# Trimming padded node columns from the attention layers (maximum and sums) and the graph-convolution layer

A Trainium2 kernel in raw Bass, reviewed for correctness before it was run.

## The reference

~~~python
import numpy as np
import jax
import jax.numpy as jnp
def _softmax(x, axis=-1):
    return jax.nn.softmax(x, axis=axis)
def _gelu(x):
    return jax.nn.gelu(x, approximate=True)
def _silu(x):
    return jax.nn.silu(x)
def _sigmoid(x):
    return jax.nn.sigmoid(x)
def _layernorm(x, axis=-1, eps=1e-05):
    m = jnp.mean(x, axis=axis, keepdims=True)
    v = jnp.var(x, axis=axis, keepdims=True)
    return (x - m) / jnp.sqrt(v + eps)
def _scatter_add(tgt, idx, src, axis=0):
    return tgt.at[idx].add(src)
def _segment_sum(src, seg, n):
    return jax.ops.segment_sum(src, seg, n)
kernel_name = 'mk_gnn_preln_d4_gnn_r32_75fcd3'
def setup_inputs(seed: int=0):
    np.random.seed(seed)
    _w = jnp.asarray
    def _rec_inputs():
        import jax
        import jax.numpy as jnp
        _gk = jax.random.key(seed)
        x = -0.000202 + 1 * jax.random.normal(jax.random.fold_in(_gk, 1), (3125, 128), jnp.float32)
        src = jax.random.randint(jax.random.fold_in(_gk, 2), (100000,), 0, 3125, jnp.int32)
        dst = jnp.minimum((3125 * jax.random.uniform(jax.random.fold_in(_gk, 3), (100000,)) ** 2.0).astype(jnp.int32), 99999)
        _o = jnp.argsort(dst, stable=True)
        src = src[_o]
        dst = dst[_o]
        edge_type_16 = jax.random.randint(jax.random.fold_in(_gk, 13), (100000,), 0, 16, jnp.int32)
        edge_weight = 0.00171547 + 0.999346 * jax.random.normal(jax.random.fold_in(_gk, 14), (100000,), jnp.float32)
        return (x, src, dst, edge_type_16, edge_weight)
    x, src, dst, edge_type_16, edge_weight = _rec_inputs()
    def _L0_gnn_setup():
        import jax, jax.numpy as jnp
        import numpy as np
        N = 50000
        E = 20000
        D = 128
        key = jax.random.key(seed)
        k1, k2, k3, k4 = jax.random.split(key, 4)
        feat = jax.random.normal(k1, (N, D), dtype=jnp.float32)
        edge_weight = jax.random.normal(k2, (E,), dtype=jnp.float32)
        src = jax.random.randint(k3, (E,), 0, N)
        dst = jax.random.randint(k4, (E,), 0, N)
        beta = jnp.ones((1,), dtype=jnp.float32)
        eps = jnp.zeros((1,), dtype=jnp.float32)
        return {'feat': feat, 'edge_weight': edge_weight, 'src': src, 'dst': dst, 'beta': beta, 'eps': eps}
    _L0_gnn_all = _L0_gnn_setup()
    _L0_gnn_in = {k: v for k, v in _L0_gnn_all.items() if k in ('beta', 'eps')}
    del _L0_gnn_all
    def _L1_gnn_setup():
        import jax, jax.numpy as jnp
        import numpy as np
        N_NODES = 3125
        N_EDGES = 50000
        D_FEAT = 128
        HEADS = 4
        C_OUT = 32
        NEG_SLOPE = 0.2
        def _glorot(key, shape):
            fan = shape[0] + shape[-1]
            s = jnp.sqrt(6.0 / fan)
            return jax.random.uniform(key, shape, jnp.float32, -s, s)
        def gat_layer(x, W, att_src, att_dst, bias, src, dst, n):
            H, C = att_src.shape
            h = (x @ W).reshape(n, H, C)
            a_src = jnp.einsum('nhc,hc->nh', h, att_src)
            a_dst = jnp.einsum('nhc,hc->nh', h, att_dst)
            e = jax.nn.leaky_relu(a_src[src] + a_dst[dst], NEG_SLOPE)
            m = jax.ops.segment_max(e, dst, num_segments=n)
            ex = jnp.exp(e - m[dst])
            denom = jax.ops.segment_sum(ex, dst, num_segments=n)
            alpha = ex / denom[dst]
            out = jax.ops.segment_sum(alpha[:, :, None] * h[src], dst, num_segments=n)
            return out.reshape(n, H * C) + bias
        key = jax.random.key(seed)
        ks = jax.random.split(key, 10)
        x = jax.random.normal(ks[0], (N_NODES, D_FEAT), jnp.float32)
        src = jax.random.randint(ks[1], (N_EDGES,), 0, N_NODES)
        off = jax.random.randint(ks[2], (N_EDGES,), 1, N_NODES)
        dst = (src + off) % N_NODES
        edge_index = jnp.stack([src, dst]).astype(jnp.int64)
        HC = HEADS * C_OUT
        params = dict(W1=_glorot(ks[3], (D_FEAT, HC)), att_src1=_glorot(ks[4], (HEADS, C_OUT)), att_dst1=_glorot(ks[5], (HEADS, C_OUT)), b1=jnp.zeros((HC,), jnp.float32), W2=_glorot(ks[6], (HC, HC)), att_src2=_glorot(ks[7], (HEADS, C_OUT)), att_dst2=_glorot(ks[8], (HEADS, C_OUT)), b2=jnp.zeros((HC,), jnp.float32))
        return dict(x=x, edge_index=edge_index, **params)
    _L1_gnn_all = _L1_gnn_setup()
    _L1_gnn_in = {k: v for k, v in _L1_gnn_all.items() if k in ('W1', 'att_src1', 'att_dst1', 'b1', 'W2', 'att_src2', 'att_dst2', 'b2')}
    del _L1_gnn_all
    def _L2_gnn_setup():
        import jax, jax.numpy as jnp
        import numpy as np
        N, D, E, L = (50000, 128, 50000, 3)
        EPS = 1e-05
        key = jax.random.key(seed)
        ks = jax.random.split(key, 6)
        x = jax.random.normal(ks[0], (N, D), dtype=jnp.float32)
        edge_index = jax.random.randint(ks[1], (2, E), 0, N, dtype=jnp.int64)
        edge_weight = jax.random.uniform(ks[2], (E,), dtype=jnp.float32)
        W = jax.random.normal(ks[3], (L, D, D), dtype=jnp.float32) * 0.05
        b = jnp.zeros((L, D), dtype=jnp.float32)
        gamma = jnp.ones((L, D), dtype=jnp.float32)
        beta = jnp.zeros((L, D), dtype=jnp.float32)
        return {'x': x, 'edge_index': edge_index, 'edge_weight': edge_weight, 'W': W, 'b': b, 'gamma': gamma, 'beta': beta}
    _L2_gnn_all = _L2_gnn_setup()
    _L2_gnn_in = {k: v for k, v in _L2_gnn_all.items() if k in ('W', 'b', 'gamma', 'beta')}
    del _L2_gnn_all
    def _L3_gnn_setup():
        import jax, jax.numpy as jnp
        import numpy as np
        N_NODES = 50000
        N_EDGES = 25000
        D_IN = 128
        D_HID = 128
        N_RELS = 16
        key = jax.random.key(seed)
        ks = jax.random.split(key, 7)
        node_feats = jax.random.normal(ks[0], (N_NODES, D_IN), dtype=jnp.float32)
        src = jax.random.randint(ks[1], (N_EDGES,), 0, N_NODES, dtype=jnp.int32)
        dst = jax.random.randint(ks[2], (N_EDGES,), 0, N_NODES, dtype=jnp.int32)
        edge_types = jax.random.randint(ks[3], (N_EDGES,), 0, N_RELS, dtype=jnp.int32)
        rel_weights = jax.random.normal(ks[4], (N_RELS, D_IN, D_HID), dtype=jnp.float32) / np.sqrt(D_IN)
        w_lin = jax.random.normal(ks[5], (D_IN, D_HID), dtype=jnp.float32) / np.sqrt(D_IN)
        b_lin = jax.random.normal(ks[6], (D_HID,), dtype=jnp.float32) * 0.01
        return {'node_feats': node_feats, 'src': src, 'dst': dst, 'edge_types': edge_types, 'rel_weights': rel_weights, 'w_lin': w_lin, 'b_lin': b_lin}
    _L3_gnn_all = _L3_gnn_setup()
    _L3_gnn_in = {k: v for k, v in _L3_gnn_all.items() if k in ('rel_weights', 'w_lin', 'b_lin')}
    del _L3_gnn_all
    return {'x': x, 'src': src, 'dst': dst, 'edge_type_16': edge_type_16, 'edge_weight': edge_weight, 'L0_gnn_beta': _L0_gnn_in['beta'], 'L0_gnn_eps': _L0_gnn_in['eps'], 'L1_gnn_W1': _L1_gnn_in['W1'], 'L1_gnn_att_src1': _L1_gnn_in['att_src1'], 'L1_gnn_att_dst1': _L1_gnn_in['att_dst1'], 'L1_gnn_b1': _L1_gnn_in['b1'], 'L1_gnn_W2': _L1_gnn_in['W2'], 'L1_gnn_att_src2': _L1_gnn_in['att_src2'], 'L1_gnn_att_dst2': _L1_gnn_in['att_dst2'], 'L1_gnn_b2': _L1_gnn_in['b2'], 'L2_gnn_W': _L2_gnn_in['W'], 'L2_gnn_b': _L2_gnn_in['b'], 'L2_gnn_gamma': _L2_gnn_in['gamma'], 'L2_gnn_beta': _L2_gnn_in['beta'], 'L3_gnn_rel_weights': _L3_gnn_in['rel_weights'], 'L3_gnn_w_lin': _L3_gnn_in['w_lin'], 'L3_gnn_b_lin': _L3_gnn_in['b_lin']}
def reference(x, src, dst, edge_type_16, edge_weight, L0_gnn_beta, L0_gnn_eps, L1_gnn_W1, L1_gnn_att_src1, L1_gnn_att_dst1, L1_gnn_b1, L1_gnn_W2, L1_gnn_att_src2, L1_gnn_att_dst2, L1_gnn_b2, L2_gnn_W, L2_gnn_b, L2_gnn_gamma, L2_gnn_beta, L3_gnn_rel_weights, L3_gnn_w_lin, L3_gnn_b_lin):
    import jax
    import jax.numpy as jnp
    def _L0_gnn_ref(feat, edge_weight, src, dst, beta, eps):
        import jax, jax.numpy as jnp
        import numpy as np
        N = 50000
        E = 20000
        D = 128
        n = feat.shape[0]
        norm = jnp.linalg.norm(feat, axis=-1, keepdims=True)
        norm_h = feat / jnp.maximum(norm, 1e-12)
        e = beta[0] * edge_weight
        seg_max = jax.ops.segment_max(e, src, num_segments=n)
        ex = jnp.exp(e - seg_max[src])
        seg_sum = jax.ops.segment_sum(ex, src, num_segments=n)
        p = ex / seg_sum[src]
        msg = norm_h[src] * p[:, None]
        h = jax.ops.segment_sum(msg, dst, num_segments=n)
        return (1.0 + eps[0]) * feat + h
    def _L1_gnn_ref(x, edge_index, W1, att_src1, att_dst1, b1, W2, att_src2, att_dst2, b2):
        import jax, jax.numpy as jnp
        import numpy as np
        N_NODES = 3125
        N_EDGES = 50000
        D_FEAT = 128
        HEADS = 4
        C_OUT = 32
        NEG_SLOPE = 0.2
        def _glorot(key, shape):
            fan = shape[0] + shape[-1]
            s = jnp.sqrt(6.0 / fan)
            return jax.random.uniform(key, shape, jnp.float32, -s, s)
        def gat_layer(x, W, att_src, att_dst, bias, src, dst, n):
            H, C = att_src.shape
            h = (x @ W).reshape(n, H, C)
            a_src = jnp.einsum('nhc,hc->nh', h, att_src)
            a_dst = jnp.einsum('nhc,hc->nh', h, att_dst)
            e = jax.nn.leaky_relu(a_src[src] + a_dst[dst], NEG_SLOPE)
            m = jax.ops.segment_max(e, dst, num_segments=n)
            ex = jnp.exp(e - m[dst])
            denom = jax.ops.segment_sum(ex, dst, num_segments=n)
            alpha = ex / denom[dst]
            out = jax.ops.segment_sum(alpha[:, :, None] * h[src], dst, num_segments=n)
            return out.reshape(n, H * C) + bias
        n = x.shape[0]
        loop = jnp.arange(n, dtype=edge_index.dtype)
        src = jnp.concatenate([edge_index[0], loop])
        dst = jnp.concatenate([edge_index[1], loop])
        h = gat_layer(x, W1, att_src1, att_dst1, b1, src, dst, n)
        h = jax.nn.elu(h)
        h = gat_layer(h, W2, att_src2, att_dst2, b2, src, dst, n)
        h = jax.nn.elu(h)
        return h
    def _L2_gnn_ref(x, edge_index, edge_weight, W, b, gamma, beta):
        import jax, jax.numpy as jnp
        import numpy as np
        N, D, E, L = (50000, 128, 50000, 3)
        EPS = 1e-05
        src, dst = (edge_index[0], edge_index[1])
        n = x.shape[0]
        deg = jax.ops.segment_sum(edge_weight, dst, num_segments=n)
        deg_safe = jnp.where(deg > 0, deg, 1.0)
        dinv = jnp.where(deg > 0, jax.lax.rsqrt(deg_safe), 0.0)
        norm = dinv[src] * edge_weight * dinv[dst]
        h = x
        h_last = None
        for l in range(W.shape[0]):
            xl = h @ W[l]
            msgs = norm[:, None] * xl[src]
            agg = jax.ops.segment_sum(msgs, dst, num_segments=n) + b[l]
            hr = agg if h_last is None else agg + h_last
            h_last = hr
            mean = hr.mean(axis=0)
            var = hr.var(axis=0)
            hn = (hr - mean) * jax.lax.rsqrt(var + EPS) * gamma[l] + beta[l]
            h = jax.nn.relu(hn)
        return h
    def _L3_gnn_ref(node_feats, src, dst, edge_types, rel_weights, w_lin, b_lin):
        import jax, jax.numpy as jnp
        import numpy as np
        N_NODES = 50000
        N_EDGES = 25000
        D_IN = 128
        D_HID = 128
        N_RELS = 16
        n = node_feats.shape[0]
        h_rel = jnp.einsum('ni,rih->rnh', node_feats, rel_weights)
        msg = h_rel[edge_types, src]
        msg_sum = jax.ops.segment_sum(msg, dst, num_segments=n)
        cnt = jax.ops.segment_sum(jnp.ones((msg.shape[0], 1), msg.dtype), dst, num_segments=n)
        node_msg = msg_sum / jnp.maximum(cnt, 1.0)
        return jnp.tanh(node_msg + node_feats @ w_lin + b_lin)
    edge_index = jnp.stack([src, dst])
    h = jnp.maximum(_layernorm(x, axis=-1), 0.0)
    x = x + _L0_gnn_ref(h, edge_weight, src, dst, L0_gnn_beta, L0_gnn_eps)
    h = jnp.maximum(_layernorm(x, axis=-1), 0.0)
    x = x + _L1_gnn_ref(h, edge_index, L1_gnn_W1, L1_gnn_att_src1, L1_gnn_att_dst1, L1_gnn_b1, L1_gnn_W2, L1_gnn_att_src2, L1_gnn_att_dst2, L1_gnn_b2)
    h = jnp.maximum(_layernorm(x, axis=-1), 0.0)
    x = x + _L2_gnn_ref(h, edge_index, edge_weight, L2_gnn_W, L2_gnn_b, L2_gnn_gamma, L2_gnn_beta)
    h = jnp.maximum(_layernorm(x, axis=-1), 0.0)
    x = x + _L3_gnn_ref(h, src, dst, edge_type_16, L3_gnn_rel_weights, L3_gnn_w_lin, L3_gnn_b_lin)
    return x
_drawn_inputs = setup_inputs
def setup_inputs(seed=0):
    import zlib
    import numpy as np
    out = dict(_drawn_inputs(seed))
    spreads = {'L1_gnn_b1': (0.0, 0.1),
     'L1_gnn_b2': (0.0, 0.1),
     'L2_gnn_b': (0.0, 0.8),
     'L2_gnn_gamma': (1.0, 0.2),
     'L2_gnn_beta': (0.0, 0.1)}
    factors = {'L1_gnn_att_dst1': 5.997,
     'L1_gnn_att_src2': 8.0,
     'L1_gnn_att_dst2': 8.0,
     'L3_gnn_b_lin': 8.0}
    for name, (base, spread) in spreads.items():
        noise = np.random.default_rng([zlib.crc32(name.encode()), seed]).standard_normal(out[name].shape)
        drawn = base * np.exp(spread * noise) if base else spread * noise
        out[name] = jnp.asarray(drawn.astype(out[name].dtype))
    for name, factor in factors.items():
        out[name] = (out[name] * factor).astype(out[name].dtype)
    return out
~~~

## The kernel before

This version passed the check below.

Parts that the change does not touch are left out, as marked.

~~~python
from contextlib import ExitStack, contextmanager
import concourse.bass as bass
from concourse import mybir
FP32 = mybir.dt.float32
I32 = mybir.dt.int32
BF16 = mybir.dt.bfloat16
ALU = mybir.AluOpType
ACT = mybir.ActivationFunctionType
AX = mybir.AxisListType
P = 128
N_NODES, D = 3125, 128
N_EDGES = 100000
NT = -(-N_NODES // P)
NPAD = NT * P
LAST_ROWS = N_NODES - (NT - 1) * P
NC_ = -(-N_EDGES // P)
FULL_CHUNKS = N_EDGES // P
TAIL = N_EDGES - FULL_CHUNKS * P
CB = -(-NC_ // P)
NPAIRS = NC_ + NT - 1
G = 4
R = 4
U = R * G
B = 8
BITS = 12
BIT = 2.0 ** 50
ITERS = -(-NPAIRS // U)
NPP = CB * P
NPAIRS_PAD = ITERS * U
HEADS, HC = 4, 32
GROW3 = D + 4 * HEADS
N_RELS = 16
EPS = 1e-5
BIG = 2.0 ** 100
PAD_NODE = NPAD - 1
FAR = 1 << 20
NCELLS = NT * NT
NCH = -(-(NC_ + NCELLS) // P) * P
BB = 8
RING = 2 * BB
SELECT = 20
NOWHERE = 1 << 20
WIDE = 5
SEGS = NT // WIDE
BUFS = 2
ROOM = 6
SPOTS = 16
# ... lines 48 to 55 left out
def phase(nc):
    sems = []
    with ExitStack() as ctx:
        def give_back():
            for s in sems:
                nc.sync.sem_clear(s)
                nc.release_semaphore(s)
        ctx.callback(give_back)
        def sb(name, shape, dt=FP32):
            return ctx.enter_context(nc.sbuf_tensor(f"{name}_{nc.next_id()}", shape, dt))
        def ps(name, shape, dt=FP32):
            return ctx.enter_context(nc.psum_tensor(f"{name}_{nc.next_id()}", shape, dt))
        def sem(name, for_pool_dma=False):
            s = nc.alloc_semaphore(f"{name}_{nc.next_id()}")
# ... lines 70 to 79 left out
FETCH_BLOCK = 256
# ... lines 81 to 83 left out
def setup(nc, a, m):
    with phase(nc) as (sb, ps, sem, block_):
# ... lines 86 to 166 left out
        def _(dve):
# ... lines 168 to 187 left out
            step(v.tensor_scalar(ev[:, :, :], w_raw[:, :, :], m.beta[:, 0:1], None, ALU.mult))
            v.scalar_tensor_tensor(rec[:, :, 3, :], rec[:, :, 3, :], float(NPAD), rec[:, :, 0, :], ALU.mult, ALU.add).then_inc(rec_ready, 1)
            dve.wait_ge(spread, 1)
            for b in range(CB):
# ... lines 192 to 254 left out
def source_softmax(nc, m):
# ... lines 256 to 259 left out
    with phase(nc) as (sb, ps, sem, block_):
# ... lines 261 to 292 left out
        K = 9
# ... lines 294 to 325 left out
        def _(dve):
# ... lines 327 to 332 left out
            v.memset(m.seg_sum[:, :], 0.0)
            v.memset(m.seg_max[:, :], -BIG).then_inc(d_, 1)
            def place(n, b):
                v.tensor_tensor(onehot[:, b, :, :], mid(m.iota[:, :], B), bc(m.lo_col[:, at(n * B, B)], P), ALU.is_equal)
            def begin(n, b):
                cols = at(n * B, B)
                v.tensor_tensor(hi1[:, b, :, :], mid(m.iota[:, 0:NT], B), bc(m.hi_col[:, cols], NT), ALU.is_equal)
                dve.wait_ge(laid, n + 1)
                v.tensor_reduce(mx[:, b, :], alike[:, b, :, :], AX.X, ALU.max).then_inc(peaked, 1)
                dve.wait_ge(peaked, n + 1)
                v.tensor_tensor(below[:, b, :], m.ev_col[:, cols], mx[:, b, :], ALU.subtract).then_inc(gap1, 1)
            def complete(n, b):
                dve.wait_ge(exp1, n + 1)
# ... lines 346 to 357 left out
            with loop(dve, blocks // 2) as i:
                for b in range(2):
# ... lines 360 to 369 left out
                    v.tensor_tensor(gap[:, 0:B, :], chunk_max[:, :, :], mid(new_max[:, :], B), ALU.subtract)
                    v.tensor_tensor(gap[:, B, :], m.seg_max[:, :], new_max[:, :], ALU.subtract).then_inc(gap2, 1)
                    place(blk + 2, b)
                    dve.wait_ge(exp2, blk + 1)
# ... lines 374 to 391 left out
            step(v.tensor_reduce(norm[:, :], sq[:, :, :], AX.X, ALU.add))
            v.tensor_scalar(norm[:, :], norm[:, :], 1e-24, None, ALU.max).then_inc(n2, 1)
            step(v.tensor_scalar(den[:, :], m.seg_sum[:, :], 0.5, None, ALU.max))
            dve.wait_ge(root2, 1)
# ... lines 396 to 422 left out
            dve.wait_ge(picked, rounds)
            v.tensor_tensor(top_pair[:, :], m.ev_pair[:, 0:NPAIRS_PAD], top_pair[:, :], ALU.subtract).then_inc(lowered, 1)
            dve.wait_ge(shared_out, 1)
        @block.scalar
# ... lines 427 to 486 left out
def cells(nc, m):
    KB = NCH // P
    with phase(nc) as (sb, ps, sem, block_):
# ... lines 490 to 530 left out
        def _(sp):
# ... lines 532 to 540 left out
            for b in range(CB):
                if b >= 2:
                    sp.wait_ge(ranked, per_block * (b - 1))
                sp.dma_start(row[b % 2], m.first_dram[b * P:(b + 1) * P, :].rearrange("(o p) t -> o (p t)", o=1)).then_inc(row_in[b % 2], 16)
            sp.wait_ge(ends_ready, 1)
            with nc.allow_non_contiguous_dma(reason="one number a tile"):
# ... lines 547 to 659 left out
        def _(pe):
# ... lines 661 to 683 left out
            for g, js in enumerate(groups):
# ... lines 685 to 690 left out
                at0 = (js[0] - b * P) * NT
                last = nc.tensor.matmul(out, ones[0:1, :], row[b % 2][:, at0:at0 + n * NT], start=False, stop=True).then_inc(ranked, 1)
def sort_edges(nc, m, pool, moved):
    for gi in range(ITERS * R):
# ... lines 695 to 702 left out
LOAD = 12
PER_LOAD = LOAD // G
LOADS = 8
GROUPS = NPAIRS_PAD // G
TURNS = NCH // BB
STAGES = 4
LATER = 16
GROUP_AT = [LATER + g * (TURNS - LATER) // GROUPS for g in range(GROUPS)]
def dense_and_l0(nc, m):
    LAST = NT * SEGS
    groups_of = [[g for g in range(GROUPS) if GROUP_AT[g] == n] for n in range(TURNS)]
    with phase(nc) as (sb, ps, sem, block_):
# ... lines 715 to 774 left out
        def _(dve):
# ... lines 776 to 797 left out
            v.memset(acc, 0.0)
            v.memset(total[:, 0:6 * 512], 0.0).then_inc(cleared, 1)
            dve.wait_ge(cleared, 2)
            v.tensor_copy(clean[:, WIDE - 1, 1, :], m.ident[:, :]).then_inc(cleared, 1)
            v.tensor_copy(total[:, P:2 * P], m.ident[:, :]).then_inc(cleared, 1)
            v.sem_inc(freed, BUFS)
            dve.wait_ge(cleared, 4)
# ... lines 805 to 863 left out
def layernorm_relu(nc, m, out):
    with phase(nc) as (sb, ps, sem, block_):
# ... lines 866 to 884 left out
        def _(act):
            act.wait_ge(var_ready, 1)
            nc.scalar.activation(var[:, :], var[:, :], ACT.Sqrt).then_inc(root, 1)
def tile_times(pe, word, k, scale):
    down = P.bit_length() - scale.bit_length()
    return pe.snap((word >> (5 * k + down)) & (31 * scale), min_val=0, max_val=31 * scale)
AHEAD = 16
SLOTS = AHEAD * G
def relation_sum(nc, m):
# ... lines 894 to 896 left out
    with phase(nc) as (sb, ps, sem, block_):
# ... lines 898 to 905 left out
        def _(pool):
            for q, cs in enumerate(loads):
                if q >= AHEAD:
                    pool.wait_ge(summed, min(q - AHEAD + lag, len(groups)))
                for c in cs:
                    pool.indirect_dma_start(ring[:, c % SLOTS, :], None, m.rel_dram[:, :],
                                            bass.IndirectOffsetOnAxis(ap=m.rel_col[:, c:c + 1], axis=0)).then_inc(fetched[q % AHEAD], 16)
        @block.vector
        def _(dve):
# ... lines 915 to 924 left out
            for b in range(7):
                tiles = slice(4 * b, min(4 * b + 4, NT))
                n = min(4 * b + 4, NT) - 4 * b
                step(v.tensor_copy(m.acc[:, tiles, 0:D], total[:, b * 512:b * 512 + n * D].rearrange("p (t f) -> p t f", f=D)))
        @block.tensor
        def _(pe):
            pe.wait_ge(cleared, 1)
            for b in range(7):
                nc.tensor.matmul(total[:, b * 512:(b + 1) * 512], zeros[:, 0:P], zeros[:, :], start=True, stop=False)
            for gi, js in enumerate(groups):
                word = pe.value_load(m.word_row[0:1, gi + 1:gi + 2])
# ... lines 936 to 938 left out
                for k, j in enumerate(js):
                    col = tile_times(pe, word, k, D)
                    slot = pe.snap(((SLOTS + j % SLOTS) * D - col) & ((SLOTS - 1) * D), min_val=0, max_val=(SLOTS - 1) * D)
                    rows = ring[:, :, :].rearrange("p u f -> p (u f)")[:, at(slot, D)]
                    last = nc.tensor.matmul(total[:, at(col, D)], onehot[:, j % U, :], rows, start=False, stop=False, skip_group_check=True)
                last.then_inc(summed, 1)
            for b in range(7):
                last = nc.tensor.matmul(total[:, b * 512:(b + 1) * 512], zeros[:, 0:P], zeros[:, :], start=False, stop=True)
            last.then_inc(closed, 1)
def split3(dve, step, v, x, parts, rest, back):
    step(v.tensor_copy(rest, x))
    for k, part in enumerate(parts):
        step(v.tensor_copy(part, rest))
        step(v.tensor_copy(back, part))
        if k < 2:
            step(v.tensor_tensor(rest, rest, back, ALU.subtract))
def flip_nodes(nc, m, src, dst):
    with phase(nc) as (sb, ps, sem, block_):
        psum = ps("flip", [P, 2, 4, P])
        flipped, taken = sem("flipped"), sem("taken")
        block = block_()
        groups = [range(t, min(t + 4, NT)) for t in range(0, NT, 4)]
        @block.tensor
        def _(pe):
# ... lines 963 to 969 left out
        def _(act):
            for g, tiles in enumerate(groups):
                act.wait_ge(flipped, g + 1)
                n = len(tiles)
                nc.scalar.activation(dst[:, tiles[0] * P:(tiles[0] + n) * P].rearrange("p (k e) -> p k e", k=n),
                                     psum[:, g % 2, 0:n, :], ACT.Copy).then_inc(taken, 1)
def project(nc, m, weight, out, scale=None):
    with phase(nc) as (sb, ps, sem, block_):
        w = sb("w", [P, D])
# ... lines 979 to 983 left out
            sp.dma_start(w[:, :], weight).then_inc(w_in, 16)
        @block.tensor
        def _(pe):
            pe.wait_ge(w_in, 16)
            for t in range(NT):
                if t >= 4:
                    pe.wait_ge(taken, t - 3)
                nc.tensor.matmul(psum[:, t % 4, 0:D], m.hT[:, t * P:(t + 1) * P], w[:, :], start=True, stop=True).then_inc(done, 1)
        @block.scalar
        def _(act):
            for t in range(NT):
                act.wait_ge(done, t + 1)
                kw = {} if scale is None else {"scale": scale[:, t:t + 1]}
                nc.scalar.activation(out[:, t, 0:D], psum[:, t % 4, 0:D], ACT.Copy, **kw).then_inc(taken, 1)
def row_of(v):
    return v.unsqueeze(0).to_broadcast([P, v.shape[0]])
def l0_finish(nc, m):
    with phase(nc) as (sb, ps, sem, block_):
        d_ = sem("d")
        block = block_()
        @block.vector
        def _(dve):
            v = nc.vector
            step = Chain(dve, d_)
            step(v.scalar_tensor_tensor(m.x[:, :, :], m.h[:, :, :], m.eps1[:, 0:1], m.x[:, :, :], ALU.mult, ALU.add))
            sums = m.acc2[:, :, :].rearrange("p t f -> p (t f)")[:, 0:NPAD].rearrange("p (t f) -> p t f", f=D)
            step(v.tensor_tensor(m.x[:, :, :], m.x[:, :, :], sums, ALU.add))
HALF = NPAD // 2
PIECE = HALF // 4
FLOOR = 3e38
def gat_layer(nc, m, weight, att_src, att_dst, bias, first):
    blocks = [slice(k * 512, min(k * 512 + 512, NPAD)) for k in range(7)]
    acc, acc2, h = (r.rearrange("p t f -> p (t f)") for r in (m.acc[:, :, :], m.acc2[:, :, :], m.h[:, :, :]))
    with phase(nc) as (sb0, ps0, sem0, block0):
        hw = sb0("hw", [P, NT, HEADS, 2 * HC])
        a_src, a_dst, b_row = sb0("a_src", [P, 2, NT, HEADS]), sb0("a_dst", [P, NT, HEADS]), sb0("b_row", [P, D])
        top = sb0("top", [P, NT, HEADS])
        att_rep = sb0("att_rep", [P, 3, HEADS, P])
        hwT = sb0("hwT", [P, NPAD])
        with phase(nc) as (sb, ps, sem, block_):
            w, att = sb("w", [P, D]), sb("att", [P, 2])
            low, high, att_h = sb("low", [P, HEADS]), sb("high", [P, HEADS]), sb("att_h", [P, 2, HEADS])
            psum = ps("proj", [P, 8, 512])
            w_in, att_in, d_, ready, done, taken, scored, noted, projected, laid = (
                sem(n) for n in ("w_in", "att_in", "d", "ready", "done", "taken", "scored", "noted", "projected", "laid"))
            block = block_()
            @block.sync
            def _(sp):
                sp.dma_start(w[:, :], weight).then_inc(w_in, 16)
                with nc.allow_non_contiguous_dma(reason="a number a partition"):
                    for k, v in enumerate((att_src, att_dst)):
                        sp.dma_start(att[:, k:k + 1], v.rearrange("h c -> (h c)").unsqueeze(1)).then_inc(att_in, 16)
                    sp.dma_start(b_row[:, :], row_of(bias)).then_inc(att_in, 16)
            @block.vector
            def _(dve):
# ... lines 1039 to 1059 left out
            def _(act):
                for k, cols in enumerate(blocks):
                    act.wait_ge(done, k + 1)
                    nc.scalar.activation(hwT[:, cols], psum[:, k % 2, 0:cols.stop - cols.start], ACT.Copy).then_inc(taken, 1)
            @block.tensor
            def _(pe):
                pe.wait_ge(w_in, 16)
                for k, cols in enumerate(blocks):
                    if k >= 2:
                        pe.wait_ge(taken, k - 1)
                    nc.tensor.matmul(psum[:, k % 2, 0:cols.stop - cols.start], w[:, :], m.hT[:, cols], start=True, stop=True).then_inc(done, 1)
                for t in range(NT):
                    if t >= 4:
                        pe.wait_ge(laid, t - 3)
                    nc.tensor.matmul(psum[:, 2 + t % 4, 0:D], m.hT[:, t * P:(t + 1) * P], w[:, :], start=True, stop=True).then_inc(projected, 1)
                pe.wait_ge(taken, len(blocks))
                pe.wait_ge(ready, 1)
                for t in range(NT):
# ... lines 1078 to 1080 left out
        with phase(nc) as (sb, ps, sem, block_):
            row = sb("row", [P, HEADS, NPAD])
            mask = [sb("mask0", [P, NPAD], BF16), sb("mask1", [P, NPAD], BF16)]
            dump = [acc[:, 0:NPAD], sb("dump", [P, NPAD])[:, :]]
            cols_of = [r[:, 0:NPAD].rearrange("p (t d) -> p t d", d=P) for r in (h, acc2)]
            ones = sb("ones", [P, 1])
            there = sb("there", [P, 2, NPAD], BF16) if first else None
            ident_b, minus = sb("ident_b", [P, P], BF16), sb("minus", [P, 1])
            psum, sums = ps("rows", [P, 4, 512]), ps("sums", [P, 512])
# ... lines 1090 to 1096 left out
            SPAN = 5
            STEPS = NT // SPAN
            kind, into = (1, m.cnt) if first else (0, m.deg)
            @block.sync
            def _(sp):
                def load(T):
# ... lines 1103 to 1107 left out
                    if not first:
                        if T >= 2:
                            sp.wait_ge(topped, HEADS * (T - 1))
                        sp.dma_start(mask[T % 2][:, :], m.mask_dram[T]).then_inc(mask_in[T % 2], 16)
                load(0)
                load(1)
                for T in range(NT):
                    if first:
                        sp.wait_ge(masked, STEPS * (T + 1))
                        sp.dma_start(m.mask_dram[T], mask[T % 2][:, :]).then_inc(out[T % 2], 16)
                    if T + 2 < NT:
                        load(T + 2)
# ... lines 1120 to 1145 left out
            def _(act):
                for q, (k, cols) in enumerate(pieces):
                    act.wait_ge(spread, q + 1)
                    nc.scalar.activation(row[:, k, cols], psum[:, q % 4, 0:cols.stop - cols.start], ACT.Copy).then_inc(taken, 1)
                if first:
                    for T in range(NT):
# ... lines 1152 to 1154 left out
                        for s in range(STEPS):
                            n = T * STEPS + s
                            act.wait_ge(turned, n + 1)
                            nc.scalar.activation(mask[T % 2][:, s * SPAN * P:(s + 1) * SPAN * P], turn[n % 2][:, 0:SPAN * P], ACT.Identity,
                                                 bias=minus[:, 0:1], scale=BIG).then_inc(masked, 1)
            @block.vector
            def _(dve):
                v = nc.vector
                def mark(T):
                    dve.wait_ge(col_in[T % 2], 16 * (T // 2 + 1))
                    if T >= 2:
                        dve.wait_ge(turned, STEPS * (T - 1))
                    v.tensor_scalar(there[:, T % 2, :], cols_of[T % 2].rearrange("p t d -> p (t d)"), 1.0, None, ALU.min).then_inc(marked, 1)
                v.memset(ones[:, :], 1.0)
                v.memset(minus[:, :], -BIG)
                v.tensor_copy(ident_b[:, :], m.ident[:, :]).then_inc(ready, 1)
                dve.wait_ge(ready, 1)
                if first:
                    mark(0)
                for T in range(NT):
                    if first:
                        if T + 1 < NT:
                            mark(T + 1)
                        dve.wait_ge(masked, STEPS * (T + 1))
                    else:
                        dve.wait_ge(mask_in[T % 2], 16 * (T // 2 + 1))
                    for k in range(HEADS):
                        if T == 0:
                            dve.wait_ge(taken, 7 * (k + 1))
                        if T * HEADS + k >= 2:
                            dve.wait_ge(topped, T * HEADS + k - 1)
                        v.tensor_tensor_reduce(dump[k % 2], row[:, k, :], mask[T % 2][:, :], 1.0, -BIG, ALU.add, ALU.max,
                                               top[:, T, k:k + 1]).then_inc(topped, 1)
                dve.wait_ge(topped, HEADS * NT)
                step = Chain(dve, d_)
                step(v.tensor_tensor(top[:, :, :], top[:, :, :], a_dst[:, :, :], ALU.add))
                step(v.scalar_tensor_tensor(top[:, :, :], top[:, :, :], 0.2, top[:, :, :], ALU.mult, ALU.max))
                dve.wait_ge(counted, NT)
                step(v.tensor_scalar(into[:, :], sums[:, 0:NT], -1.0 if first else 0.0, None, ALU.add))
        gat_sums(nc, m, hw, a_src, b_row, top, att_rep, hwT)
UNITS = 2 * NT
BLOCKS = -(-HALF // P)
def gat_sums(nc, m, hw, a_src, b_row, top, att_rep, hwT):
    parts = [(h, g) for h in range(2) for g in range(2)]
    last_unit = UNITS * len(parts)
    pieces = [slice(q * PIECE, (q + 1) * PIECE) for q in range(4)]
    acc, acc2, h_ = (r.rearrange("p t f -> p (t f)") for r in (m.acc[:, :, :], m.acc2[:, :, :], m.h[:, :, :]))
    with phase(nc) as (sb, ps, sem, block_):
        steep, flat = sb("steep", [P, 2, 2, HALF]), sb("flat", [P, 2, 2, HALF])
        count = sb("count", [P, 2, HALF])
        minus, diag = sb("minus", [P, P]), sb("diag", [P, BLOCKS, P])
        shared = sb("shared", [P, BLOCKS, P])
        both = shared[:, :, :].rearrange("p b n -> p (b n)")
        y, tail = (both[:, k * BLOCKS * 2 * HC:(k + 1) * BLOCKS * 2 * HC] for k in range(2))
        share = sb("share", [P, BLOCKS, 2])
        z = [h_[:, 0:HALF], h_[:, HALF:], acc[:, 0:HALF], acc[:, HALF:2 * HALF]]
        p = [acc2[:, 0:HALF], acc2[:, HALF:2 * HALF], sb("p", [P, HALF])[:, :]]
        saved = sb("saved", [P, HALF])[:, :]
        body = saved[:, 0:BLOCKS * 2 * HC]
        psum = ps("sums", [P, 8, 512])
        peaked, exped, weighed, used = (sem(n) for n in ("peaked", "exped", "weighed", "used"))
        diag_made, lifted, laid = (sem(n) for n in ("diag_made", "lifted", "laid"))
        kept, across, shared_out, scaled, biased, split, curved, back, put = (
            sem(n) for n in ("kept", "across", "shared_out", "scaled", "biased", "split", "curved", "back", "put"))
        count_in = [sem(f"count_in{k}") for k in range(2)]
        block = block_()
        def banks(i):
            return i % 2 * 4
        def across_view(i):
            flat_ = psum[:, banks(i):banks(i) + 4, :].rearrange("p q n -> p (q n)")[:, 0:BLOCKS * P]
            return flat_.rearrange("p (b k c) -> p b k c", b=BLOCKS, k=2)
        def by_block(t):
            return t.rearrange("p (b k c) -> p b k c", b=BLOCKS, k=2)
        def of_unit(n):
            i, u = n // UNITS, n % UNITS
            h, g = parts[i]
            return i, h, u // 2, 2 * g + u % 2, u % 2
        @block.sync
        def _(sp):
            for n in range(len(parts) * NT):
                h = parts[n // NT][0]
                if n >= 2:
                    sp.wait_ge(weighed, 2 * (n - 1))
                sp.dma_start(count[:, n % 2, :], m.ac_dram[n % NT][:, 1, h * HALF:(h + 1) * HALF]).then_inc(count_in[n % 2], 16)
        @block.scalar
        def _(act):
# ... lines 1241 to 1252 left out
            def bend(i):
                act.wait_ge(biased, i + 1)
                nc.scalar.activation(body, y, ACT.Relu)
                nc.scalar.activation(tail, y, ACT.Relu, scale=-1.0).then_inc(split, 1)
            def shrink(i):
                act.wait_ge(split, 2 * i + 1)
                nc.scalar.activation(tail, tail, ACT.Exp, scale=-1.0).then_inc(split, 1)
            def put_back(i):
                h, g = parts[i]
                act.wait_ge(back, i + 1)
                rows = slice(g * 2 * HC, (g + 1) * 2 * HC)
                flat_ = psum[0:2 * HC, banks(i):banks(i) + 4, :].rearrange("p q n -> p (q n)")
                nc.scalar.activation(m.hT[rows, h * HALF:(h + 1) * HALF], flat_[:, 0:HALF], ACT.Copy).then_inc(put, 1)
            for r in range(8):
                lay(0, r)
# ... lines 1268 to 1289 left out
        def _(dve):
            v = nc.vector
            def turn(j, kk):
                h, g = parts[j]
                tiles = slice(h * HALF // P, h * HALF // P + BLOCKS)
                if kk and j >= 2:
                    dve.wait_ge(back, j - 1)
                v.tensor_tensor((diag, shared)[kk][:, :, :], mid(m.ident[:, :], BLOCKS), bc(top[:, tiles, 2 * g + kk], P), ALU.mult).then_inc(diag_made, 1)
            def peak(n):
# ... lines 1299 to 1301 left out
                if n >= 4:
                    dve.wait_ge(weighed, n - 3)
                v.scalar_tensor_tensor(z[n % 4], steep[:, i % 2, kk, :], a_src[:, 0, t, k:k + 1], flat[:, i % 2, kk, :], ALU.add, ALU.max).then_inc(peaked, 1)
            def divide(i):
                dve.wait_ge(across, i + 1)
                v.reciprocal(share[:, :, :], across_view(i)[:, :, :, HC]).then_inc(shared_out, 1)
            def scale(i):
                dve.wait_ge(shared_out, i + 1)
                v.tensor_tensor(by_block(y), across_view(i)[:, :, :, 0:HC], bc(share[:, :, :], HC), ALU.mult).then_inc(scaled, 1)
# ... lines 1311 to 1323 left out
            for n in range(last_unit):
# ... lines 1325 to 1331 left out
                if n >= 3:
                    dve.wait_ge(used, n - 2)
                v.scalar_tensor_tensor(p[n % 3], z[n % 4], FLOOR, count[:, n // 2 % 2, :], ALU.min, ALU.mult).then_inc(weighed, 1)
                if i:
                    if u == 9:
# ... lines 1337 to 1418 left out
def dinv_along(nc, m):
    with phase(nc) as (sb, ps, sem, block_):
# ... lines 1421 to 1426 left out
        def _(dve):
            v = nc.vector
            step = Chain(dve, d_)
            v.memset(ones[:, :], 1.0)
            step(v.tensor_scalar(m.cnt_inv[:, :], m.cnt[:, :], 1.0, None, ALU.max))
            step(v.reciprocal(m.cnt_inv[:, :], m.cnt_inv[:, :]))
            step(v.tensor_scalar(pos[:, :], m.deg[:, :], 0.0, None, ALU.is_gt))
            step(v.tensor_tensor(safe[:, :], m.deg[:, :], pos[:, :], ALU.mult))
            step(v.tensor_tensor(safe[:, :], safe[:, :], pos[:, :], ALU.subtract))
            v.tensor_scalar(safe[:, :], safe[:, :], 1.0, None, ALU.add).then_inc(lifted, 1)
            dve.wait_ge(root, 1)
# ... lines 1438 to 1440 left out
            dve.wait_ge(done, 1)
            v.tensor_copy(m.dinv_row[:, :], psum[:, 0:NPAD])
        @block.scalar
        def _(act):
            act.wait_ge(lifted, 1)
            nc.scalar.activation(safe[:, :], safe[:, :], ACT.Sqrt).then_inc(root, 1)
        @block.tensor
        def _(pe):
            pe.wait_ge(ready, 1)
            flat = diag[:, :, :].rearrange("p t d -> p (t d)")
            for b in range(7):
                cols = slice(b * 512, min(b * 512 + 512, NPAD))
                last = nc.tensor.matmul(psum[:, cols], ones[:, :], flat[:, cols], start=True, stop=True)
            last.then_inc(done, 1)
STRIPS = 5
def gcn_layer(nc, m, l, weight, b, gamma, beta):
    with phase(nc) as (sb, ps, sem, block_):
        w, xl = sb("w", [P, D]), sb("xl", [P, NT, D])
        strip = sb("strip", [P, STRIPS, NPAD])
        par = sb("par", [P, 3])
        pieces = [(s, min(s + 512, N_NODES)) for s in range(0, N_NODES, 512)]
        stats, mv = sb("stats", [P, len(pieces), 6]), sb("mv", [P, 2])
        scale, shift = sb("scale", [P, 1]), sb("shift", [P, 1])
        total = ps("total", [P, 8 * 512])
        w_in, p_in, done, taken, used, d_, var_ready, root = (
            sem(n) for n in ("w_in", "p_in", "done", "taken", "used", "d", "var_ready", "root"))
        strip_in = [sem(f"strip_in{k}") for k in range(STRIPS)]
        block = block_()
        blocks = [slice(k * 512, min(k * 512 + 512, NPAD)) for k in range(7)]
        @block.sync
        def _(sp):
            sp.dma_start(w[:, :], weight).then_inc(w_in, 16)
            with nc.allow_non_contiguous_dma(reason="a number a partition"):
                for k, v in enumerate((b, gamma, beta)):
                    sp.dma_start(par[:, k:k + 1], v.unsqueeze(1)).then_inc(p_in, 16)
            for t in range(NT):
                if t >= STRIPS:
                    sp.wait_ge(used, t - STRIPS + 1)
                sp.dma_start(strip[:, t % STRIPS, :], m.ac_dram[t][:, 0, :]).then_inc(strip_in[t % STRIPS], 16)
        @block.tensor
        def _(pe):
            pe.wait_ge(w_in, 16)
            for t in range(NT):
                if t >= 4:
                    pe.wait_ge(taken, t - 3)
                nc.tensor.matmul(total[:, t % 4 * 512:t % 4 * 512 + D], m.hT[:, t * P:(t + 1) * P], w[:, :], start=True, stop=True).then_inc(done, 1)
            pe.wait_ge(taken, NT)
            for t in range(NT):
                pe.wait_ge(strip_in[t % STRIPS], 16 * (t // STRIPS + 1))
                into = strip[:, t % STRIPS, :]
                for cols in blocks:
                    last = nc.tensor.matmul(total[:, cols], xl[:, t, :], into[:, cols], start=t == 0, stop=t == NT - 1)
                last.then_inc(used, 1)
        @block.scalar
        def _(act):
            for t in range(NT):
                act.wait_ge(done, t + 1)
                nc.scalar.activation(xl[:, t, :], total[:, t % 4 * 512:t % 4 * 512 + D], ACT.Copy, scale=m.dinv[:, t:t + 1]).then_inc(taken, 1)
            act.wait_ge(var_ready, 1)
            nc.scalar.activation(scale[:, :], scale[:, :], ACT.Sqrt).then_inc(root, 1)
        @block.vector
        def _(dve):
            v = nc.vector
            step = Chain(dve, d_)
            dve.wait_ge(p_in, 48)
            dve.wait_ge(used, NT)
            step(v.tensor_tensor(m.hT[:, :], total[:, 0:NPAD], m.dinv_row[:, :], ALU.mult))
            if l == 0:
                step(v.tensor_scalar(m.lastT[:, :], m.hT[:, :], par[:, 0:1], None, ALU.add))
            else:
                step(v.scalar_tensor_tensor(m.lastT[:, :], m.hT[:, :], par[:, 0:1], m.lastT[:, :], ALU.add, ALU.add))
            for k, (s, e) in enumerate(pieces):
                step(v.bn_stats(stats[:, k, :], m.lastT[:, s:e]))
            step(v.bn_aggr(mv[:, :], stats[:, :, :].rearrange("p k s -> p (k s)")))
            v.tensor_scalar(scale[:, :], mv[:, 1:2], EPS, None, ALU.add).then_inc(var_ready, 1)
            dve.wait_ge(root, 1)
            step(v.reciprocal(scale[:, :], scale[:, :]))
            step(v.tensor_tensor(scale[:, :], scale[:, :], par[:, 1:2], ALU.mult))
            step(v.tensor_scalar(m.hT[:, :], m.lastT[:, :], mv[:, 0:1], scale[:, 0:1], ALU.subtract, ALU.mult))
            step(v.tensor_scalar(m.hT[:, :], m.hT[:, :], par[:, 2:3], 0.0, ALU.add, ALU.max))
def rgcn_table(nc, m, rel_weights):
    with phase(nc) as (sb, ps, sem, block_):
        w = sb("w", [P, N_RELS, D])
        rows = sb("rows", [P, 2, N_RELS, D])
        psum = ps("rel", [P, 2, 4, 512])
        w_in, done, taken = sem("w_in"), sem("done"), sem("taken")
        out = [sem("out0"), sem("out1")]
        block = block_()
        table = m.rel_dram.rearrange("(r t p) f -> t p r f", r=N_RELS, p=P)
        @block.sync
        def _(sp):
            sp.dma_start(w[:, :, :], rel_weights.rearrange("r i h -> i r h")).then_inc(w_in, 16)
            for t in range(NT):
                sp.wait_ge(taken, 4 * (t + 1))
                sp.dma_start(table[t], rows[:, t % 2, :, :]).then_inc(out[t % 2], 16)
            for k in range(2):
                sp.wait_ge(out[k], 16 * ((NT + 1 - k) // 2))
        @block.tensor
        def _(pe):
            pe.wait_ge(w_in, 16)
            for t in range(NT):
                for g in range(4):
                    if t >= 2:
                        pe.wait_ge(taken, 4 * (t - 2) + g + 1)
                    nc.tensor.matmul(psum[:, t % 2, g, :], m.hT[:, t * P:(t + 1) * P],
                                     w[:, 4 * g:4 * g + 4, :].rearrange("p r f -> p (r f)"), start=True, stop=True).then_inc(done, 1)
        @block.scalar
# ... lines 1548 to 1555 left out
def rgcn_finish(nc, m, b_lin, out_dram):
    with phase(nc) as (sb, ps, sem, block_):
# ... lines 1558 to 1568 left out
        def _(dve):
            v = nc.vector
            step = Chain(dve, d_)
            step(v.tensor_tensor(m.acc[:, :, 0:D], m.acc[:, :, 0:D], bc(m.cnt_inv[:, :], D), ALU.mult))
            step(v.tensor_tensor(m.acc[:, :, 0:D], m.acc[:, :, 0:D], m.acc2[:, :, 0:D], ALU.add))
            dve.wait_ge(b_in, 16)
            v.tensor_tensor(m.acc[:, :, 0:D], m.acc[:, :, 0:D], mid(b_row[:, :], NT), ALU.add).then_inc(ready, 1)
            dve.wait_ge(tanhed, 1)
            v.tensor_tensor(m.x[:, :, :], m.x[:, :, :], m.acc[:, :, 0:D], ALU.add).then_inc(final, 1)
        @block.scalar
        def _(act):
            act.wait_ge(ready, 1)
            nc.scalar.activation(m.acc[:, :, 0:D], m.acc[:, :, 0:D], ACT.Tanh).then_inc(tanhed, 1)
class Memory:
    pass
def gnn_kernel(nc, a, out_dram, stop=99):
    m = Memory()
    with ExitStack() as ctx:
        def sb(name, shape, dt=FP32):
            return ctx.enter_context(nc.sbuf_tensor(name, shape, dt))
# ... lines 1589 to 1591 left out
        m.x, m.h = sb("x", [P, NT, D]), sb("h", [P, NT, D])
        m.acc, m.acc2 = sb("acc", [P, NT, D]), sb("acc2", [P, NT, GROW3])
        m.dinv, m.cnt_inv, m.deg, m.cnt = (sb(n, [P, NT]) for n in ("dinv", "cnt_inv", "deg", "cnt"))
        m.rel_col, m.loc_pair = sb("rel_col", [P, NPP], I32), sb("loc_pair", [P, NPP])
        m.word_row = sb("word_row", [1, 1 + NPP // G], I32)
        def dram(name, shape, dt=FP32):
            return nc.dram_tensor(name, shape, dt, kind="Internal").ap()
        m.rec_dram = dram("rec_dram", [NPP, 4 * P])
        m.bits_dram, m.values_dram = dram("bits_dram", [BITS, NPP * P], BF16), dram("values_dram", [3, NPP * P], BF16)
        m.l0_dram, m.lo_dram = dram("l0_dram", [NPAD, D]), dram("lo_dram", [NPP * P], BF16)
        m.rel_dram = dram("rel_dram", [N_RELS * NPAD, D])
        m.first_dram, m.cell_dram = dram("first_dram", [NPP, NT]), dram("cell_dram", [NCH])
        m.cells_dram, m.ends_dram = dram("cells_dram", [P * NCH, 3]), dram("ends_dram", [NT * SEGS], I32)
# ... lines 1605 to 1607 left out
        with ExitStack() as tables:
            m.spot_row, m.need_row, m.ends_row = (tables.enter_context(nc.sbuf_tensor(n, [1, k], I32)) for n, k in (
                ("spot_row", NCH // G), ("need_row", NCH // G), ("ends_row", NT * SEGS)))
            m.near_row, m.base_row = (tables.enter_context(nc.sbuf_tensor(n, [1, NPP // G], I32)) for n in ("near_row", "base_row"))
            m.src_pair = tables.enter_context(nc.sbuf_tensor("src_pair", [P, NPP], I32))
            m.share_pair = tables.enter_context(nc.sbuf_tensor("share_pair", [P, NPAIRS_PAD], FP32))
            with ExitStack() as early:
                def sb0(name, shape, dt=FP32):
                    return early.enter_context(nc.sbuf_tensor(name, shape, dt))
# ... lines 1617 to 1626 left out
        if stop > 1:
            with ExitStack() as middle:
                def sb1(name, shape):
                    return middle.enter_context(nc.sbuf_tensor(name, shape, FP32))
# ... lines 1631 to 1636 left out
        if stop > 2:
            with ExitStack() as late:
                m.lastT = late.enter_context(nc.sbuf_tensor("lastT", [P, NPAD], FP32))
                m.dinv_row = late.enter_context(nc.sbuf_tensor("dinv_row", [P, NPAD], FP32))
# ... lines 1641 to 1653 left out
_INS = ['x', 'src', 'dst', 'edge_type_16', 'edge_weight', 'L0_gnn_beta', 'L0_gnn_eps', 'L1_gnn_W1', 'L1_gnn_att_src1',
        'L1_gnn_att_dst1', 'L1_gnn_b1', 'L1_gnn_W2', 'L1_gnn_att_src2', 'L1_gnn_att_dst2', 'L1_gnn_b2', 'L2_gnn_W',
        'L2_gnn_b', 'L2_gnn_gamma', 'L2_gnn_beta', 'L3_gnn_rel_weights', 'L3_gnn_w_lin', 'L3_gnn_b_lin']
def kernel(**inputs):
# ... lines 1658 to 1663 left out
    for name in _INS:
        v = _np.ascontiguousarray(inputs[name])
        arrays[f"in_{name}"] = v
        args[name] = nc.dram_tensor(f"in_{name}", v.shape, _mybir.dt.from_np(v.dtype), kind="ExternalInput").ap()
    out = nc.dram_tensor("out_x", (N_NODES, D), FP32, kind="ExternalOutput").ap()
# ... lines 1669 to 1672 left out
~~~

## The change

The kernel pads 3125 nodes to 3200, and several wide Vector and TensorE passes spend time on columns that belong to no node. This version makes the two halves of the attention sums 1568 columns each instead of 1600. It runs the neighbour maximum over the 3125 real source columns, and limits the graph-convolution matmuls and elementwise passes to the real columns. Padded columns that are no longer rewritten keep earlier finite values, which no real node reads.

~~~diff
--- before.py
+++ after.py
@@ -1007,9 +1007,9 @@
             step = Chain(dve, d_)
             step(v.scalar_tensor_tensor(m.x[:, :, :], m.h[:, :, :], m.eps1[:, 0:1], m.x[:, :, :], ALU.mult, ALU.add))
             sums = m.acc2[:, :, :].rearrange("p t f -> p (t f)")[:, 0:NPAD].rearrange("p (t f) -> p t f", f=D)
             step(v.tensor_tensor(m.x[:, :, :], m.x[:, :, :], sums, ALU.add))
-HALF = NPAD // 2
+HALF = -(-N_NODES // 64) * 32
 PIECE = HALF // 4
 FLOOR = 3e38
 def gat_layer(nc, m, weight, att_src, att_dst, bias, first):
     blocks = [slice(k * 512, min(k * 512 + 512, NPAD)) for k in range(7)]
@@ -1182,9 +1182,9 @@
                         if T == 0:
                             dve.wait_ge(taken, 7 * (k + 1))
                         if T * HEADS + k >= 2:
                             dve.wait_ge(topped, T * HEADS + k - 1)
-                        v.tensor_tensor_reduce(dump[k % 2], row[:, k, :], mask[T % 2][:, :], 1.0, -BIG, ALU.add, ALU.max,
+                        v.tensor_tensor_reduce(dump[k % 2][:, 0:N_NODES], row[:, k, 0:N_NODES], mask[T % 2][:, 0:N_NODES], 1.0, -BIG, ALU.add, ALU.max,
                                                top[:, T, k:k + 1]).then_inc(topped, 1)
                 dve.wait_ge(topped, HEADS * NT)
                 step = Chain(dve, d_)
                 step(v.tensor_tensor(top[:, :, :], top[:, :, :], a_dst[:, :, :], ALU.add))
@@ -1206,9 +1206,9 @@
         shared = sb("shared", [P, BLOCKS, P])
         both = shared[:, :, :].rearrange("p b n -> p (b n)")
         y, tail = (both[:, k * BLOCKS * 2 * HC:(k + 1) * BLOCKS * 2 * HC] for k in range(2))
         share = sb("share", [P, BLOCKS, 2])
-        z = [h_[:, 0:HALF], h_[:, HALF:], acc[:, 0:HALF], acc[:, HALF:2 * HALF]]
+        z = [h_[:, 0:HALF], h_[:, HALF:2 * HALF], acc[:, 0:HALF], acc[:, HALF:2 * HALF]]
         p = [acc2[:, 0:HALF], acc2[:, HALF:2 * HALF], sb("p", [P, HALF])[:, :]]
         saved = sb("saved", [P, HALF])[:, :]
         body = saved[:, 0:BLOCKS * 2 * HC]
         psum = ps("sums", [P, 8, 512])
@@ -1465,9 +1465,10 @@
         w_in, p_in, done, taken, used, d_, var_ready, root = (
             sem(n) for n in ("w_in", "p_in", "done", "taken", "used", "d", "var_ready", "root"))
         strip_in = [sem(f"strip_in{k}") for k in range(STRIPS)]
         block = block_()
-        blocks = [slice(k * 512, min(k * 512 + 512, NPAD)) for k in range(7)]
+        blocks = [slice(k * 512, min(k * 512 + 512, N_NODES)) for k in range(7)]
+        hT, lastT = m.hT[:, 0:N_NODES], m.lastT[:, 0:N_NODES]
         @block.sync
         def _(sp):
             sp.dma_start(w[:, :], weight).then_inc(w_in, 16)
             with nc.allow_non_contiguous_dma(reason="a number a partition"):
@@ -1503,22 +1504,22 @@
             v = nc.vector
             step = Chain(dve, d_)
             dve.wait_ge(p_in, 48)
             dve.wait_ge(used, NT)
-            step(v.tensor_tensor(m.hT[:, :], total[:, 0:NPAD], m.dinv_row[:, :], ALU.mult))
+            step(v.tensor_tensor(hT, total[:, 0:N_NODES], m.dinv_row[:, 0:N_NODES], ALU.mult))
             if l == 0:
-                step(v.tensor_scalar(m.lastT[:, :], m.hT[:, :], par[:, 0:1], None, ALU.add))
+                step(v.tensor_scalar(lastT, hT, par[:, 0:1], None, ALU.add))
             else:
-                step(v.scalar_tensor_tensor(m.lastT[:, :], m.hT[:, :], par[:, 0:1], m.lastT[:, :], ALU.add, ALU.add))
+                step(v.scalar_tensor_tensor(lastT, hT, par[:, 0:1], lastT, ALU.add, ALU.add))
             for k, (s, e) in enumerate(pieces):
                 step(v.bn_stats(stats[:, k, :], m.lastT[:, s:e]))
             step(v.bn_aggr(mv[:, :], stats[:, :, :].rearrange("p k s -> p (k s)")))
             v.tensor_scalar(scale[:, :], mv[:, 1:2], EPS, None, ALU.add).then_inc(var_ready, 1)
             dve.wait_ge(root, 1)
             step(v.reciprocal(scale[:, :], scale[:, :]))
             step(v.tensor_tensor(scale[:, :], scale[:, :], par[:, 1:2], ALU.mult))
-            step(v.tensor_scalar(m.hT[:, :], m.lastT[:, :], mv[:, 0:1], scale[:, 0:1], ALU.subtract, ALU.mult))
-            step(v.tensor_scalar(m.hT[:, :], m.hT[:, :], par[:, 2:3], 0.0, ALU.add, ALU.max))
+            step(v.tensor_scalar(hT, lastT, mv[:, 0:1], scale[:, 0:1], ALU.subtract, ALU.mult))
+            step(v.tensor_scalar(hT, hT, par[:, 2:3], 0.0, ALU.add, ALU.max))
 def rgcn_table(nc, m, rel_weights):
     with phase(nc) as (sb, ps, sem, block_):
         w = sb("w", [P, N_RELS, D])
         rows = sb("rows", [P, 2, N_RELS, D])
~~~

## The check

The check is the build for the chip, then a run in the instruction-level simulator with its race detector on. The run must end, and the outputs must be finite and agree with the reference within bounds. The ways it can end:

A. it passes
B. a data race: two accesses to the same memory (SBUF, PSUM or DRAM) that nothing orders, a PSUM bank conflict among them
C. a semaphore race: a wait that different increments can meet, or an increment or clear that is not ordered with a wait and can change what the wait sees
D. deadlock or hang: instructions wait on each other for ever, whether the build finds the cycle, the simulator stops, or the run times out
E. NaN or inf turns up in an output or on the way
F. wrong values: finite, but they differ from the reference by more than the check allows
G. a read of memory that was never written or still holds another tile's data, or an access out of bounds
H. the build refuses the kernel: no space, an operand or instruction that the hardware rules do not allow, or a check of the builder such as low-precision accumulation
I. the chip stops the program with an error

## The review, before the run

**Sizes.** `HALF` becomes 49*32 = 1568 and `PIECE` 392, which fits a 512-column bank. `BLOCKS` stays 13, so `diag`, `shared`, `y`, `tail` and `body` keep their sizes. `2*HALF` is 3136, so every real node is covered, along with pad columns 3125 to 3135.

`z[1]` now ends at `2*HALF`, so its shape matches `steep`. The `acc` and `acc2` slices stay inside their tensors.

**Second-half offset.** `h * HALF // P` is still 12, but the half now starts 32 columns into tile 12 instead of 64. The `diag` columns needed are 32 to 1599 of 1664. A hard-coded 64 in the omitted TensorE code would give wrong values. The visible code derives everything from `HALF`, so this is a modest risk.

**Last block.** It holds 32 nodes instead of 64. `v.reciprocal(share..., across_view(i)[:, :, :, HC])` still reads all 128 partitions, so partitions 32 to 127 of block 12 see old sums. That is bank 3, columns 0 to 127, written by the fourth piece on all partitions. These are finite sums of real nodes, as partitions 64 to 127 were before.

**Semaphores.** No increment, wait or trip count changes. The count DMA, `weighed`, `used`, `topped` and `strip_in` sequences are the same, and the new access ranges, both halves taken together, lie within the old ones. No new race, deadlock or bank conflict follows.

**Graph convolution.** The last block is 53 columns wide. Every later read of `total`, `lastT` and `dinv_row` stops at 3125, and `bn_stats` already did. Pad columns of `hT` keep finite layernorm output. They enter `xl` times `dinv`, and pad sources have no edge to a real node. Safe.

**`hT` after attention.** Columns 3136 to 3199 keep the finite input of the layer. Safe.

**The neighbour maximum deserves the least trust.** `mask` has destinations on partitions and sources in columns, 0 at an edge and `-BIG` elsewhere. The identity seeded into `clean` and `total`, and the `-1.0` in the `m.cnt` line, show that every node has a self loop, pads included.

A pad destination (tile 24, partitions 53 to 127) has its self loop at a source column of 3125 or more. The reduce now reads `row[:, k, 0:N_NODES]` and `mask[...][:, 0:N_NODES]`, so that partition sees only `-BIG`.

Its `top` is therefore -2^100, about -1.27e30. After `0.2, ..., ALU.mult, ALU.max` it is about -2.5e29. Previously it was the pad node's own small score.

`turn` places this value on the diagonal. The layout step subtracts it, so `steep` and `flat` hold about +2.5e29 for pads 3125 to 3135, which the 1568-column second half still processes. `peak` keeps that value, and the exponential of it overflows fp32 to inf in `z`, for every source row.

`FLOOR` acts only afterwards, in `v.scalar_tensor_tensor(p[n % 3], z[n % 4], FLOOR, count..., ALU.min, ALU.mult)`. It turns inf into 3e38 before the multiply. The pad self loop then gives a finite denominator of 3e38, and its reciprocal, about 3.3e-39, is harmless. Node 3199, which may carry extra padding edges, is outside the halves. Real outputs should therefore stay right.

What remains is an inf written by ScalarE on the way. In the old version exponents for non-neighbours were differences of modest scores, probably far below 88, so `FLOOR` was likely never exercised. If the simulator insists on finite intermediates, the run stops at the first exponential of tile 0 in the second half of layer 1. If it tolerates inf, the version passes.

**Build.** The sliced operands have equal shapes and start partition 0. Odd counts are legal, and no new space is needed.

Chances: A 37%, B 2%, C 1%, D 1%, E 48%, F 7%, G 2%, H 1%, I 1%.

Forecast: E

## The result

The version produced NaN or inf.

~~~text
NonfiniteError: dt.float32@h_set:[[3200, 128], [1, 1568]]_acted has 1408 nonfinite elements, 0.701530612244898%
~~~

## The repair

A later version passed the same check. Against the failing version:

~~~diff
--- before.py
+++ after.py
@@ -1177,19 +1177,19 @@
                             mark(T + 1)
                         dve.wait_ge(masked, STEPS * (T + 1))
                     else:
                         dve.wait_ge(mask_in[T % 2], 16 * (T // 2 + 1))
                     for k in range(HEADS):
                         if T == 0:
                             dve.wait_ge(taken, 7 * (k + 1))
                         if T * HEADS + k >= 2:
                             dve.wait_ge(topped, T * HEADS + k - 1)
-                        v.tensor_tensor_reduce(dump[k % 2][:, 0:N_NODES], row[:, k, 0:N_NODES], mask[T % 2][:, 0:N_NODES], 1.0, -BIG, ALU.add, ALU.max,
+                        v.tensor_tensor_reduce(dump[k % 2][:, 0:2 * HALF], row[:, k, 0:2 * HALF], mask[T % 2][:, 0:2 * HALF], 1.0, -BIG, ALU.add, ALU.max,
                                                top[:, T, k:k + 1]).then_inc(topped, 1)
                 dve.wait_ge(topped, HEADS * NT)
                 step = Chain(dve, d_)
                 step(v.tensor_tensor(top[:, :, :], top[:, :, :], a_dst[:, :, :], ALU.add))
                 step(v.scalar_tensor_tensor(top[:, :, :], top[:, :, :], 0.2, top[:, :, :], ALU.mult, ALU.max))
                 dve.wait_ge(counted, NT)
                 step(v.tensor_scalar(into[:, :], sums[:, 0:NT], -1.0 if first else 0.0, None, ALU.add))
         gat_sums(nc, m, hw, a_src, b_row, top, att_rep, hwT)
 UNITS = 2 * NT
~~~

## Why

The fault lies in the trimmed reduce of `gat_layer`, combined with the width of the halves in `gat_sums`:

`v.tensor_tensor_reduce(dump[k % 2][:, 0:N_NODES], row[:, k, 0:N_NODES], mask[T % 2][:, 0:N_NODES], 1.0, -BIG, ALU.add, ALU.max,`

The maximum now looks at sources 0 to 3124. The sums still process destinations 0 to `2 * HALF - 1`, which is 3135. Destinations 3125 to 3135 are therefore padded nodes that still get exponentials, but their maximum is taken without the source column that holds their own edge.

The mask comes from `ACT.Identity` with `bias=minus` and `scale=BIG`, so it is 0 at an edge and `-BIG` elsewhere. Within columns 0 to 3124 such a padded node has only `-BIG`. Adding an ordinary score to -2^100 in fp32 leaves -2^100, because one unit in the last place there is far larger than the score. Adding `a_dst` also changes nothing. The `0.2` step with `ALU.mult, ALU.max` then gives about -2.5e29.

`turn` places this value on the diagonal, and it enters the exponent with its sign reversed. The lines that lay out `steep` and `flat` are left out, but the result fits an exponent of about +2.5e29. `exp` of that is inf for every source, because the bad term belongs to the destination.

The tool's count pins this down. Eleven padded destinations times 128 source partitions is 1408, and 1408 of 128 × 1568 is the printed 0.7015%. The access pattern, with row step 3200 and 1568 columns in `h`, is that of `z[0]` or `z[1]`.

The first unit of the second half is n = 100, since `UNITS` is 50 and `parts[2]` is `(1, 0)`. It uses `z[100 % 4]`, which is `z[0]`, a slice of `h`. That fits, although the message prints no offset, so the unit and the layer are inferred. The first half holds only real nodes. `FLOOR` comes too late: its `ALU.min` reads `z` after the exponential has been written there.

The repair changes only this line, replacing `N_NODES` by `2 * HALF` in all three slices. The eleven self-loop columns return to the maximum, so each of those destinations is shifted by its own score. Had these nodes no edge in those columns, the wider range would not have helped. The passing run therefore also supports the self loops.

Nodes 3136 to 3199 still have their own columns outside the reduce. They are also outside both halves, so their huge `top` is not used for an exponential that is kept. This is a cure, because the maximum now reads the self-loop column of every destination that the two halves process.

The `HALF`, `z` and `gcn_layer` edits remain in the passing version. For this failure, what matters about `HALF` is how many padded nodes it leaves in the second half. With the halves at 1568 columns, the `z` and `gcn_layer` trims play no part in the failure.

## On a chip

Not settled. The ScalarE page gives +Inf in, +Inf out for `exp`, but not what a finite 2.5e29 gives, and no chip run is shown. By the code, an inf would be cut to 3e38 by `FLOOR` and would first affect only padded columns, but 3e38 times a feature above about 1.13 overflows fp32 again, and whether that later reaches real nodes is not shown.

## The review in hindsight

The forecast was right. The deciding step compared two ranges: the reduce stops at 3125, while "the 1568-column second half still processes" pads 3125 to 3135. From there it worked out -2^100, the 0.2 factor and an overflow "for every source row", and the tool's 1408 = 11 × 128 confirms that picture. It also saw that `FLOOR` acts only after the exponential.

One step was too quick: "The pad self loop then gives a finite denominator of 3e38, and its reciprocal, about 3.3e-39, is harmless." That looks only at the denominator. The same weight of 3e38 also multiplies the padded node's features, and one above about 1.13 in size would take that product past the fp32 maximum; the printed code does not show how large those features are. Padded rows are later contracted against zeros, as in `total[:, cols], xl[:, t, :], into[:, cols]`, where inf or NaN times zero would not stay confined. So "Real outputs should therefore stay right" was not shown, although the run stopped before it mattered.

## What to carry to other kernels

When padding is trimmed from a softmax, compare the range of the maximum with the range of the exponentials and sums. For every destination that is still exponentiated, padded ones included, check that the sources in its sum are inside the maximum; with none of them there, the shift comes from the mask value. Two trims rounded differently, here 3125 against 3136, leave a strip between them that only one stage covers. A clamp placed after the exponential does not satisfy a check that looks at intermediate values.
